# A change to a kernel

A Trainium2 kernel in raw Bass. Each change is traced through the code before it is run; then its result is given, and at the end why.

## The inputs

From the reference program:

~~~python
kernel_name = 'mk_seq_postln_d1_jaxref_r8_047b36'
_drawn_inputs = setup_inputs
def setup_inputs(seed: int=0):
    np.random.seed(seed)
    _w = jnp.asarray
    def _L0_attn_setup():
        import jax, jax.numpy as jnp
        import numpy as np
        B, T, C = (4, 256, 128)
        NH = 16
        HS = C // NH
        key = jax.random.key(seed)
        k1, k2, k3, k4, k5 = jax.random.split(key, 5)
        s_in = 1.0 / np.sqrt(C)
        x = jax.random.normal(k1, (B, T, C), dtype=jnp.float32)
        w_attn = jax.random.normal(k2, (C, 3 * C), dtype=jnp.float32) * s_in
        b_attn = jnp.zeros((3 * C,), dtype=jnp.float32)
        w_proj = jax.random.normal(k3, (C, C), dtype=jnp.float32) * s_in
        b_proj = jnp.zeros((C,), dtype=jnp.float32)
        return {'x': x, 'w_attn': w_attn, 'b_attn': b_attn, 'w_proj': w_proj, 'b_proj': b_proj}
    _L0_attn_in = _L0_attn_setup()
    def _L0_ffn_setup():
        import jax, jax.numpy as jnp
        import numpy as np
        DIM = 128
        def _reference_tuple_inner(x, W_r, W_k, W_v, mu_r, mu_k):
            B, T, C = x.shape
            x_prev = jnp.concatenate([jnp.zeros((B, 1, C), x.dtype), x[:, :-1, :]], axis=1)
            xr = mu_r * x + (1.0 - mu_r) * x_prev
            xk = mu_k * x + (1.0 - mu_k) * x_prev
            r = jax.nn.sigmoid(jnp.einsum('btc,dc->btd', xr, W_r))
            k = jnp.einsum('btc,dc->btd', xk, W_k)
            k_act = jnp.square(jax.nn.relu(k))
            out = r * jnp.einsum('btc,dc->btd', k_act, W_v)
            new_state = x[:, -1, :]
            return (out, new_state)
        key = jax.random.key(seed)
        ks = jax.random.split(key, 6)
        B, T, C = (8, 256, DIM)
        x = jax.random.normal(ks[0], (B, T, C), dtype=jnp.float32)
        s = 1.0 / np.sqrt(C)
        W_r = jax.random.uniform(ks[1], (C, C), jnp.float32, -s, s)
        W_k = jax.random.uniform(ks[2], (C, C), jnp.float32, -s, s)
        W_v = jax.random.uniform(ks[3], (C, C), jnp.float32, -s, s)
        mu_r = jax.random.uniform(ks[4], (C,), jnp.float32)
        mu_k = jax.random.uniform(ks[5], (C,), jnp.float32)
        return {'x': x, 'W_r': W_r, 'W_k': W_k, 'W_v': W_v, 'mu_r': mu_r, 'mu_k': mu_k}
    _L0_ffn_in = _L0_ffn_setup()
    _d = {'L0_attn_x': _L0_attn_in['x'], 'L0_attn_w_attn': _L0_attn_in['w_attn'], 'L0_attn_b_attn': _L0_attn_in['b_attn'], 'L0_attn_w_proj': _L0_attn_in['w_proj'], 'L0_attn_b_proj': _L0_attn_in['b_proj'], 'L0_ffn_W_r': _L0_ffn_in['W_r'], 'L0_ffn_W_k': _L0_ffn_in['W_k'], 'L0_ffn_W_v': _L0_ffn_in['W_v'], 'L0_ffn_mu_r': _L0_ffn_in['mu_r'], 'L0_ffn_mu_k': _L0_ffn_in['mu_k']}
    _x0 = _d['L0_attn_x']
    _d['L0_attn_x'] = jax.random.normal(jax.random.fold_in(jax.random.key(seed), 1), (8, 512, 128), dtype=_x0.dtype)
    del _x0
    return _d
def setup_inputs(seed=0):
    import zlib
    import numpy as np
    out = dict(_drawn_inputs(seed))
    spreads = {'L0_attn_b_attn': (0.0, 0.1), 'L0_attn_b_proj': (0.0, 0.1)}
    factors = {'L0_ffn_W_r': 3.02, 'L0_ffn_mu_r': 6.064}
    for name, (base, spread) in spreads.items():
        noise = np.random.default_rng([zlib.crc32(name.encode()), seed]).standard_normal(out[name].shape)
        drawn = base * np.exp(spread * noise) if base else spread * noise
        out[name] = jnp.asarray(drawn.astype(out[name].dtype))
    for name, factor in factors.items():
        out[name] = (out[name] * factor).astype(out[name].dtype)
    return out
~~~

## The kernel

This version passes the check below. Parts that the changes do not touch are left out, as marked.

~~~python
from contextlib import ExitStack
import concourse.bass as bass
from concourse import mybir
F32 = mybir.dt.float32
BF16 = mybir.dt.bfloat16
U32 = mybir.dt.uint32
ALU = mybir.AluOpType
ACT = mybir.ActivationFunctionType
P = 128
NB, T, C = 8, 512, 128
NH = 16
HD = C // NH
NT = T // P
# ... lines 14 to 17 left out
Q_PARTS = (0, 0, 0, 1, 1, 2)
K_PARTS = (0, 1, 2, 0, 1, 0)
BANDS = 8
MAX_BAND, MAX_STEP = len(Q_PARTS), 32
SIDES = 2
STACKED = NH // SIDES
HALFROWS = P // SIDES
GROUPS = 4
BATCHES = GROUPS // 2
BLK = 64
NBLK = T // BLK
VW = 32
EX_TILES = ((0,), (7, 1), (6, 2), (5, 3), (4,))
MX_TILES = ((7,), (6, 0), (5, 1), (4, 2), (3,))
UNITS = SIDES * len(EX_TILES)
STEPS = GROUPS * UNITS
# ... lines 34 to 39 stand in the diff
ACT_AT = {"xT": -38, "q": -34, "k": -31, "q_mid": -31, "k_mid": -28, "v": -22, "norm1": 66, "norm1b": 66, "x1T": 70, "kT": 72, "r": 74}
DVE_AT = {"Y0": 37, "Y0b": 38, "Y1": 54, "Y1b": 55, "ynT": 57, "add1": 60, "stats1": 60,
          "stats1b": 62, "gated": 80, "stats2": 89, "stats2b": 87}
# ... lines 43 to 61 stand in the diff
SHARED_USES = shared_uses()
def wait(eng, sem, value):
    if value > 0:
        eng.wait_ge(sem, value)
def block_kernel(nc, x, w_attn, b_attn, w_proj, b_proj, W_r, W_k, W_v, mu_r, mu_k, out):
    with ExitStack() as ctx:
        def sb(name, shape, dt=F32):
            return ctx.enter_context(nc.sbuf_tensor(name, shape, dt))
        def sem(name):
            return ctx.enter_context(nc.semaphore(name))
        ident = sb("ident", [P, P])
        mask_wide = sb("mask_wide", [P, T])
# ... lines 74 to 79 stand in the diff
        w_q = sb("w_q", [P, C])
        w_k = sb("w_k", [P, C])
        w_o = sb("w_o", [P, C])
        w_ffn = sb("w_ffn", [P, 3, C])
        w_ffnT = sb("w_ffnT", [P, 3, C])
        w_mix = sb("w_mix", [P, 5, C])
        b_q = sb("b_q", [P, 1])
        b_k = sb("b_k", [P, 1])
        b_v = sb("b_v", [P, 1])
        b_v_wide = sb("b_v_wide", [P, P])
        b_o = sb("b_o", [P, C])
# ... lines 91 to 95 left out
        x_in = [sb(f"x_in{i}", [P, NT, C]) for i in range(2)]
        x_res = [sb(f"x_res{i}", [P, NT, C]) for i in range(2)]
        xT = sb("xT", [P, T])
        q_part = sb("q_part", [P, 3, T], BF16)
        k_part = sb("k_part", [P, 3, T], BF16)
        q_full = sb("q_full", [P, T])
        k_full = sb("k_full", [P, T])
        q_rest = sb("q_rest", [P, T])
        k_rest = sb("k_rest", [P, T])
        q_st = [sb(f"q_st{i}", [P, STACKED, T], BF16) for i in range(2)]
        k_st = [sb(f"k_st{i}", [P, STACKED, T], BF16) for i in range(2)]
        vals = [sb(f"vals{i}", [P, STACKED, NBLK, VW]) for i in range(2)]
        ynT = sb("ynT", [P, T])
        h1 = sb("h1", [P, NT, C])
        x1 = sb("x1", [P, NT, C])
        x1T = sb("x1T", [P, 1 + T])
# ... lines 112 to 114 left out
        gated = sb("gated", [P, NT, C])
# ... lines 116 to 127 left out
        m_max = [sb(f"m_max{i}", [P, SIDES, NBLK]) for i in range(2)]
        masked = [sb(f"masked{i}", [P, T]) for i in range(4)]
        m_part = sb("m_part", [P, SIDES, 2, NBLK], BF16)
        m_turn = [sb(f"m_turn{i}", [P, 32], BF16) for i in range(2)]
        probs = [sb(f"probs{i}", [P, 2, UNITS * T]) for i in range(2)]
        y_rows = [sb(f"y_rows{i}", [P, T // 32, VW]) for i in range(2)]
        yn_rows = sb("yn_rows", [P, T // 32, BATCHES, 2 * HD])
        rden = [sb(f"rden{i}", [P, T // 32, 2]) for i in range(2)]
        def bank_of(name):
            return ctx.enter_context(nc.psum_tensor(name, [P, T], F32))
        mx_ps = [bank_of(f"mx_ps{i}") for i in range(MX_BANKS)]
        ex_ps = [bank_of(f"ex_ps{i}") for i in range(EX_BANKS)]
        pv_ps = bank_of("pv_ps")
        sh_ps = bank_of("sh_ps")
        head_ps = dict(zip(AHEAD_OF_ALL, (sh_ps, ex_ps[0], ex_ps[1], pv_ps, ex_ps[2], sh_ps)))
        w_in_loaded, w_loaded = sem("w_in_loaded"), sem("w_loaded")
# ... lines 144 to 150 stand in the diff
        rows_stacked = [sem(f"rows_stacked{i}") for i in range(2)]
        mx_full, mx_read = sem("mx_full"), sem("mx_read")
        ex_full, exp_done = sem("ex_full"), sem("exp_done")
        m_hi, m_parts, m_turned = sem("m_hi"), sem("m_parts"), sem("m_turned")
        pv_done, y_turned, rden_done = sem("pv_done"), sem("y_turned"), sem("rden_done")
        yn_done, yn_turned = sem("yn_done"), sem("yn_turned")
        sh_full, sh_read = sem("sh_full"), sem("sh_read")
        head_full = {name: sem(f"{name}_full") for name in AHEAD_OF_ALL}
        head_read = {name: sem(f"{name}_read") for name in AHEAD_OF_ALL}
        high = [sem("q_high"), sem("k_high")]
        mid = [sem("q_mid"), sem("k_mid")]
        low = [sem("q_low"), sem("k_low")]
        rested = [sem("q_rested"), sem("k_rested")]
# ... lines 164 to 186 left out
        EXPS, MAXIMA = NB * STEPS, NB * STEPS
        def slot_of(g, ab):
            return 4 * (g % 2) + 2 * (g // 2) + ab
        def side_rows(s):
            return slice(s * HALFROWS, (s + 1) * HALFROWS)
# ... lines 192 to 199 left out
        def ex_bank(n):
            return ex_ps[n % EX_BANKS], EX_BANKS
# ... lines 202 to 205 left out
        def wait_full(eng, name, b):
            if b == 0 and name in AHEAD_OF_ALL:
                wait(eng, head_full[name], 1)
                return head_ps[name], head_read[name]
            wait(eng, sh_full, SHARED_USES[b, name])
# ... lines 211 to 217 stand in the diff
        x1T_ps = kv_ps = [mx_ps[0], ex_ps[0]]
        proj_ps = kT_ps = [mx_ps[1], ex_ps[1]]
        r_ps = [mx_ps[2], pv_ps]
        HALF = T // 2
        def half_tiles(half):
            return range(half * NT // 2, (half + 1) * NT // 2)
        def half_cols(half):
# ... lines 225 to 244 stand in the diff
                for ab in range(2):
                    rows = q_st[b % 2][MAX_BAND::MAX_STEP, slot_of(g, ab), :].rearrange("r (i e q) -> r i e q", e=2, q=32)
                    for e in range(2):
                        first = (2 * ab + e) * 32
                        sp.dma_start(rows[:, :, e, :], turned[first:first + 32, :]
                                     ).then_inc(rows_stacked[g % 2], 16)
            def load_residual(b):
                wait(sp, x1_done, (b - 1) * NT)
                sp.dma_start(x_res[b % 2][:, :, :], x_d[b]).then_inc(xres_loaded[b % 2], 16)
            def store(b):
# ... lines 255 to 272 stand in the diff
            sp.dma_start(b_v[:, :], b_attn[2 * C:3 * C].rearrange("(p a) -> p a", a=1)).then_inc(vecs_loaded, 16)
            sp.dma_start(b_o[:, :], b_proj.partition_broadcast(P)).then_inc(vecs_loaded, 16)
            for i, m in enumerate((mu_r, mu_k)):
                sp.dma_start(mu[i][:, :], m.rearrange("(p a) -> p a", a=1)).then_inc(vecs_loaded, 16)
# ... lines 277 to 283 stand in the diff
                stack_maxima(b, 1)
# ... lines 285 to 295 stand in the diff
                if b + 2 < NB:
                    wait_read(sp, "xT", b)
                    sp.dma_start(x_in[b % 2][:, :, :], x_d[b + 2]).then_inc(xin_loaded[b % 2], 16)
                if b + 1 < NB:
                    load_residual(b + 1)
                    stack_maxima(b + 1, 0)
            store(NB - 2)
            for half in range(2):
                tiles = half_tiles(half)
                sp.wait_ge(o_done, LAST * NT + tiles.stop)
                sp.dma_start(out_d[LAST][:, tiles.start:tiles.stop, :], o_sb[:, tiles.start:tiles.stop, :]
                             ).then_inc(stored, 16)
            sp.wait_ge(stored, 16 * (NB + 1))
        @block.tensor
        def _(pe):
            mm = pe.matmul
# ... lines 312 to 316 left out
            def transpose4(name, b, src):
                ps, full = bank(name, b)
                for t in range(NT):
                    last = pe.transpose(ps[:, t * P:(t + 1) * P], src(t), ident[:, :])
                last.then_inc(full, 1)
            def x_transposed(b):
                wait(pe, xin_loaded[b % 2], (b // 2 + 1) * 16)
                transpose4("xT", b, lambda t: x_in[b % 2][:, t, :])
# ... lines 325 to 358 left out
            def logits(n):
# ... lines 360 to 370 left out
                for j in tiles:
                    w = T - j * BLK
                    for ab in range(2):
                        slot = slot_of(g, ab)
                        last = mm(ps[half_rows(ab), at:at + w], k_st[par][side_rows(s), slot, j * BLK:(j + 1) * BLK],
# ... lines 376 to 379 left out
            def weighted_values(b, h, i, groups=(0, 1)):
                B, (k, j) = b * BATCHES + h, PV_ORDER[i]
                wait(pe, exp_done, (2 * B + groups[-1]) * UNITS + SIDES * (k + 1))
                if i == 0:
                    wait(pe, y_turned, B)
                    if h == 0:
                        wait_read(pe, "v", b)
                for gp in groups:
                    for s in range(SIDES):
                        c, at = 2 * s + gp, prob_col(k, s, j)
                        last = mm(pv_ps[c * VW:(c + 1) * VW, j * BLK:T], vals[b % 2][:, 2 * c + h, j, :],
                                  probs[B % 2][:, gp, at:at + T - j * BLK],
                                  start=i == 0, stop=i == NBLK - 1, skip_group_check=True)
                if i == NBLK - 1 and groups[-1] == 1:
                    last.then_inc(pv_done, 1)
            def project(b):
                wait(pe, yn_turned, b + 1)
                ps, full = bank("proj", b)
                for t in range(NT):
                    last = mm(ps[:, t * P:(t + 1) * P], ynT[:, t * P:(t + 1) * P], w_o[:, :], start=True, stop=True)
                last.then_inc(full, 1)
            def x1_transposed(b):
                wait(pe, x1_done, b * NT + NT)
                transpose4("x1T", b, lambda t: x1[:, t, :])
            def key_products(ps, cols):
                mm(ps, w_mix[:, 0, :], x1T[:, 1 + cols.start:1 + cols.stop], start=True, stop=False)
                return mm(ps, w_mix[:, 1, :], x1T[:, cols], start=False, stop=True)
            def gate_products(ps, t):
                mm(ps, x1T[:, 1 + t * P:1 + (t + 1) * P], w_mix[:, 2, :], start=True, stop=False)
# ... lines 409 to 418 stand in the diff
                last.then_inc(full, 1)
            def ffn_out(b):
                wait(pe, kact_done, b + 1)
                ps, full = bank("kv", b)
                for t in range(NT):
# ... lines 424 to 454 stand in the diff
                if n < EXPS:
                    logits(n)
                    while issued < min(MAXIMA, n + LEAD + 1 + AHEAD.get(n % STEPS, 0)):
                        maxima(issued)
# ... lines 459 to 487 stand in the diff
                    last = mm(proj_ps[half][:, in_bank(t)], ynT[:, t * P:(t + 1) * P], w_o[:, :], start=True, stop=True)
                last.then_inc(proj_half, 1)
            for half in range(2):
                pe.wait_ge(x1_done, LAST * NT + half_tiles(half).stop)
                for t in half_tiles(half):
                    last = pe.transpose(x1T_ps[half][:, in_bank(t)], x1[:, t, :], ident[:, :])
                last.then_inc(x1T_half, 1)
            for half in range(2):
                pe.wait_ge(x1T_copied, half + 1)
                key_products(kT_ps[half][:, 0:HALF], half_cols(half)).then_inc(kT_half, 1)
                for t in half_tiles(half):
                    last = gate_products(r_ps[half][:, in_bank(t)], t)
                last.then_inc(r_half, 1)
            for half in range(2):
                pe.wait_ge(kact_half, half + 1)
                for t in half_tiles(half):
                    last = mm(kv_ps[half][:, in_bank(t)], kact[:, t * P:(t + 1) * P], w_mix[:, 4, :],
# ... lines 505 to 507 left out
        def _(act):
            def copy(name, b, dst, cols=T):
                ps, read = wait_full(act, name, b)
                act.activation(dst, ps[:, 0:cols], ACT.Copy).then_inc(read, 1)
            def exps(n):
                G, u = divmod(n, UNITS)
                B, gp = divmod(G, 2)
                s, tiles = ex_unit(u)
                if gp == 0 and u == 0:
                    wait(act, pv_done, B - 1)
                wait(act, ex_full, n + 1)
                w = sum(T - j * BLK for j in tiles)
                act.activation(probs[B % 2][:, gp, u * T:u * T + w], ex_bank(n)[0][:, 0:w], ACT.Exp, scale=SCALE
                               ).then_inc(exp_done, 1)
            q_and_k = (("q", q_part, q_rest, b_q, q_full), ("k", k_part, k_rest, b_k, k_full))
            def highs(i, b):
                name, part, _, bias, full = q_and_k[i]
                wait(act, (q_stacked, k_stacked)[i], b * (Q_DMAS, K_DMAS)[i])
                ps, read = wait_full(act, name, b)
                act.activation(part[:, 0, :], ps[:, :], ACT.Identity, bias=bias[:, 0:1]).then_inc(high[i], 1)
                if b > 0:
# ... lines 529 to 538 stand in the diff
                ps, read = wait_full(act, "v", b)
                for ab in range(2):
                    dst = vals[b % 2][half_rows(ab), :, :, ab * HD:(ab + 1) * HD].rearrange("p n j d -> p j n d")
                    src = ps[half_rows(ab), :].rearrange("p (j n d) -> p j n d", j=NBLK, d=HD)
                    last = act.activation(dst, src, ACT.Copy)
                last.then_inc(read, 1)
            def x1_columns(b):
                if b > 0:
                    wait_full(act, "kT", b - 1)
                    wait_full(act, "r", b - 1)
                copy("x1T", b, x1T[:, 1:1 + T])
            def attention_normed(b, tiles):
                wait(act, h2_done, b)
                wait(act, shift_ready[0], b + 1)
                for t in tiles:
                    act.activation(x1[:, t, :], h1[:, t, :], ACT.Identity, scale=rstd[0][:, t:t + 1],
                                   bias=shift[0][:, t:t + 1]).then_inc(x1_done, 1)
            def rectify(b):
                ps, read = wait_full(act, "kT", b)
                wait(act, kact_done, b)
                act.activation(relu[:, :], ps[:, :], ACT.Relu).then_inc(read, 1)
            def gates(b):
                if b > 0:
                    wait_read(act, "kv", b - 1)
# ... lines 563 to 574 stand in the diff
            act.wait_ge(consts_g, 12)
# ... lines 576 to 599 stand in the diff
                act.activation(x1T[:, 1 + half * HALF:1 + (half + 1) * HALF], x1T_ps[half][:, 0:HALF], ACT.Copy
                               ).then_inc(x1T_copied, 1)
            for half in range(2):
                tiles, cols = half_tiles(half), half_cols(half)
                act.wait_ge(kT_half, half + 1)
                act.activation(relu[:, cols], kT_ps[half][:, 0:HALF], ACT.Relu).then_inc(relu_half, 1)
                act.wait_ge(r_half, half + 1)
                act.activation(gate[:, tiles.start:tiles.stop, :],
                               r_ps[half][:, 0:HALF].rearrange("p (t c) -> p t c", c=C), ACT.Tanh, scale=0.5
                               ).then_inc(gate_half, 1)
        @block.vector
        def _(dve):
            def reduce_maxima(m):
# ... lines 613 to 617 left out
                at = 0
                for i in tiles:
                    n = (i + 1) * BLK
                    last = dve.tensor_tensor_reduce(
# ... lines 622 to 624 left out
                    at += n
                last.then_inc(mx_read, 1)
# ... lines 627 to 629 left out
                dve.transpose(m_turn[G % 2][:, :], m_part[:, :, :, :].rearrange("p s a i -> p (s a i)")
                              ).then_inc(m_turned, 1)
            def first_rests(i):
                name, part, rest, bias = (("q", q_part, q_rest, b_q), ("k", k_part, k_rest, b_k))[i]
                wait(dve, high[i], 1)
# ... lines 635 to 640 stand in the diff
                dve.transpose(y_rows[B % 2][:, :, :].rearrange("p k e -> p (k e)"), pv_ps[:, :]).then_inc(y_turned, 1)
            def shares(B):
                wait(dve, y_turned, B + 1)
                wait(dve, yn_done, B - 1)
                dve.reciprocal(rden[B % 2][:, :, :], y_rows[B % 2][:, :, 2 * HD:2 * HD + 2]).then_inc(rden_done, 1)
            def attention_turned(b):
                wait(dve, yn_done, (b + 1) * BATCHES)
                if b > 0:
                    wait_full(dve, "proj", b - 1)
                dve.transpose(ynT[:, :], yn_rows[:, :, :, :].rearrange("p k h e -> p (k h e)")).then_inc(yn_turned, 1)
# ... lines 651 to 654 left out
            def attention_added(b):
                wait(dve, xres_ready, b + 1)
                wait(dve, x1_done, b * NT)
                ps, read = wait_full(dve, "proj", b)
                dve.tensor_tensor(h1[:, :, :], ps[:, :].rearrange("p (t c) -> p t c", t=NT), x_res[b % 2][:, :, :],
                                  ALU.add).then_inc(read, 1)
            def attention_statistics(b, tiles):
                wait_read(dve, "proj", b)
                statistics(0, b, h1, tiles)
            def ffn_gated(b):
                wait(dve, h2_done, b)
                ps, read = wait_full(dve, "kv", b)
                wait_read(dve, "r", b)
                dve.scalar_tensor_tensor(out=gated[:, :, :], in0=gate[:, :, :], scalar=1.0,
                                         in1=ps[:, :].rearrange("p (t c) -> p t c", t=NT),
                                         op0=ALU.add, op1=ALU.mult).then_inc(read, 1)
# ... lines 671 to 701 stand in the diff
                if rest == 0 and 1 <= G <= NB * GROUPS:
# ... lines 703 to 729 stand in the diff
            dve.wait_ge(yn_done, NB * BATCHES - 1)
            wait_full(dve, "proj", LAST - 1)
            for half in range(2):
                here = slice(half * T // 64, (half + 1) * T // 64)
                dve.transpose(y[:, here, :].rearrange("p k e -> p (k e)"), pv_ps[:, half_cols(half)]).then_inc(y_half, 1)
                dve.wait_ge(y_half, half + 1)
                dve.reciprocal(rden_last[:, here, :], y[:, here, 2 * HD:2 * HD + 2]).then_inc(rden_half, 1)
                dve.wait_ge(rden_half, half + 1)
                dve.tensor_tensor(yn_rows[:, here, BATCHES - 1, :].rearrange("p k (a d) -> p k a d", d=HD),
                                  y[:, here, 0:2 * HD].rearrange("p k (a d) -> p k a d", d=HD),
# ... lines 740 to 786 left out
        def _(pool):
            def parts(G):
                wait(pool, mx_read, (G + 1) * UNITS)
                wait(pool, m_turned, G)
                m = m_max[G % 2]
                pool.tensor_copy(m_part[:, :, 0, :], m[:, :, :]).then_inc(m_hi, 1)
                wait(pool, m_hi, G + 1)
                pool.tensor_tensor(m_part[:, :, 1, :], m[:, :, :], m_part[:, :, 0, :], ALU.subtract
                                   ).then_inc(m_parts, 1)
# ... lines 796 to 869 left out
            for ab in range(2):
# ... lines 871 to 873 left out
                pool.wait_ge(mask_ready, 2 + ab)
            pool.memset(behind[:, :, :], 0.0).then_inc(mask_ready, 1)
            pool.wait_ge(mask_ready, 4)
            for ab in range(2):
                here = behind[half_rows(ab), :, :]
                pool.affine_select(out=here, in_=here, compare_op=ALU.is_ge, fill=MASKED, base=0,
                                   pattern=[[0, 2], [1, BLK]], channel_multiplier=-1).then_inc(mask_ready, 1)
                pool.wait_ge(mask_ready, 5 + ab)
            pool.memset(vals[0][:, :, :, :], 0.0).then_inc(consts_g, 1)
            pool.wait_ge(consts_g, 6)
            ones_columns(0, 6)
            pool.memset(k_st[1][:, :, :].bitcast(U32), 0).then_inc(consts_g, 1)
            pool.memset(vals[1][:, :, :, :], 0.0).then_inc(consts_g, 1)
            pool.wait_ge(consts_g, 10)
            ones_columns(1, 10)
            pool.memset(exponent[:, :], -0.5).then_inc(consts_g, 1)
# ... lines 890 to 895 stand in the diff
                                   ).then_inc(weights_mixed, 1)
            pool.wait_ge(weights_mixed, 2)
            wait_read(pool, "wT", 0)
            for k, (w, share) in enumerate(((1, mu[1]), (1, mu_rest[1]), (0, mu[0]), (0, mu_rest[0]))):
                pool.tensor_scalar(w_mix[:, k, :], w_ffnT[:, w, :], share[:, 0:1], None, ALU.mult
# ... lines 901 to 933 stand in the diff
                    tiles = half_tiles(half)
                    here = slice(tiles.start, tiles.stop)
                    pool.wait_ge(mean_var[i], tiles.stop)
                    pool.tensor_scalar(var_eps[i][:, here], mv[i][:, here, 1], EPS, None, ALU.add
                                       ).then_inc(var_ready[i], 1)
                    pool.wait_ge(var_ready[i], LAST + half + 1)
# ... lines 940 to 959 left out
~~~

## The check

Each version is built for the chip and then run in the instruction-level simulator with its race detector on. The run must end, and the outputs must be finite and agree with the reference within bounds. A version can fail by a data race, a semaphore race, a deadlock, NaN or inf, wrong values, a read of memory that it has not written, or a refusal by the build. The simulator fills memory that was never written with NaN and refuses most reads of bytes that still belong to an earlier tile.

## Change 1, to the kernel above

~~~diff
--- before.py
+++ after.py
@@ -34,6 +34,8 @@
 PV_ORDER = ((0, 0), (1, 1), (1, 7), (2, 2), (2, 6), (3, 3), (3, 5), (4, 4))
 LEAD = 20
 MX_BANKS, EX_BANKS = 3, 3
+IDLE = (5, 2, 16)
+WT_AT = 8
 AHEAD = {0: 0, 32: 1, 33: 1, 34: 3, 35: 3, 36: -1}
 PV_AT = {4: (0, 1), 6: (2, 3), 8: (4, 5), 10: (6, 7)}
 PE_AT = {"xT": -38, "q": -35, "k": -32, "v": -25, "proj": 59, "x1T": 69, "kT": 72, "r": 72, "kv": 78}
@@ -43,19 +45,31 @@
 POOL_AT = {"q_rest": -33, "k_rest": -30, "q_low": -29, "k_low": -27, "yn0": 39, "yn1": 56, "residual": 1,
            "deviations1": 64, "squares": 72, "add2": 83, "deviations2": 91, "norm2": 93}
 BEHIND = 80
+PE_END = {"proj": 59, "x1T": 69, "kT": 72, "r": 72, "kv": 78}
+ACT_END = {"norm1": 66, "norm1b": 66, "x1T": 70, "kT": 72, "r": 74}
+DVE_END = {"Y0": 37, "Y0b": 38, "Y1": 54, "Y1b": 55, "ynT": 57, "add1": 60, "stats1": 60, "stats1b": 62, "gated": 80,
+           "stats2": 89, "stats2b": 87}
+POOL_END = {"yn0": 39, "yn1": 56, "residual": 1, "deviations1": 64, "squares": 72, "add2": 83, "deviations2": 91,
+            "norm2": 93}
+PV_END = {2: (0, 1), 4: (2, 3, 4), 6: (5, 6, 7)}
+PV_LAST = {13: (0,), 15: (1, 2), 17: (3, 4), 19: (5, 6), 20: (7,)}
+TABLES = {"PE": (PE_AT, PE_END), "ACT": (ACT_AT, ACT_END), "DVE": (DVE_AT, DVE_END), "POOL": (POOL_AT, POOL_END)}
 GROUP_AT = {"parts": 0, "turn": 2}
 SHARED = tuple(PE_AT)
 AHEAD_OF_ALL = ("xT", "q", "k", "v", "wT", "bp")
-def due(table, name, n):
-    s, rest = divmod(n - table[name], STEPS)
-    first = 1 if table[name] < 0 else 0
-    last = NB - 2 if table[name] > STEPS else NB - 1
+def due(engine, name, n):
+    at, end = TABLES[engine]
+    last = NB - 2 if at[name] > STEPS else NB - 1
+    if name in end and n == last * STEPS + end[name]:
+        return last
+    s, rest = divmod(n - at[name], STEPS)
+    first, last = (0, last - 1) if name in end else (1, last)
     return s if rest == 0 and first <= s <= last else None
 def shared_uses():
     at = {}
     for step in range(NB * STEPS + BEHIND):
         for name in SHARED:
-            s = due(PE_AT, name, step)
+            s = due("PE", name, step)
             if s is not None:
                 at[s, name] = len(at) + 1
     return at
@@ -74,6 +88,7 @@
         ident_b = sb("ident_b", [P, BLK], BF16)
         behind = sb("behind", [P, 2, BLK])
         behind_b = sb("behind_b", [P, 2, BLK], BF16)
+        idle = sb("idle", [P, T], BF16)
         neg_one = sb("neg_one", [2 * NH, T], BF16)
         zero_b = sb("zero_b", [2 * NH, T], BF16)
         w_in = sb("w_in", [P, 3 * C])
@@ -144,7 +159,7 @@
         b_qk_loaded, vecs_loaded = sem("b_qk_loaded"), sem("vecs_loaded")
         xin_loaded = [sem(f"xin_loaded{i}") for i in range(2)]
         xres_loaded = [sem(f"xres_loaded{i}") for i in range(2)]
-        consts_g, consts_v = sem("consts_g"), sem("consts_v")
+        consts_g, consts_v, idle_ready = sem("consts_g"), sem("consts_v"), sem("idle_ready")
         mask_ready, weights_mixed = sem("mask_ready"), sem("weights_mixed")
         ones_stacked = [sem(f"ones_stacked{i}") for i in range(2)]
         q_stacked, k_stacked = sem("q_stacked"), sem("k_stacked")
@@ -211,7 +226,7 @@
             return sh_ps, sh_read
         def wait_read(eng, name, b):
             if b == 0 and name in AHEAD_OF_ALL:
-                wait(eng, head_read[name], 1)
+                wait(eng, head_read[name], 2 if name == "xT" else 1)
             else:
                 wait(eng, sh_read, SHARED_USES[b, name])
         LAST = NB - 1
@@ -225,20 +240,25 @@
             return slice(half * HALF, (half + 1) * HALF)
         def in_bank(t):
             return slice(t * P % HALF, t * P % HALF + P)
+        def load_bias(eng, i, bias):
+            natural = b_attn[i * C:(i + 1) * C].rearrange("(s j d a) -> s d j a", s=SIDES, d=HD, a=1)
+            for s in range(SIDES):
+                eng.dma_start(bias[side_rows(s), :], natural[s],
+                              allow_slow_non_contiguous=True).then_inc(b_qk_loaded, 16)
+        def stack(eng, which, part, b):
+            par = b % 2
+            if part == 0:
+                wait(eng, exp_done, (b - 1) * STEPS)
+                if which == 0 and b > 0:
+                    eng.dma_start(q_st[par][MAX_BAND::MAX_STEP, :, :], zero_b[:, :]).then_inc(q_stacked, 16)
+            st, part_of, sem_of = ((q_st[par], q_part, q_stacked), (k_st[par], k_part, k_stacked))[which]
+            wait(eng, (high, mid, low)[part][which], b + 1)
+            for band, band_part in enumerate((Q_PARTS, K_PARTS)[which]):
+                if band_part == part:
+                    eng.dma_start(st[band::BANDS, :, :], part_of[:, part, :]).then_inc(sem_of, 16)
         block = ctx.enter_context(nc.Block())
         @block.sync
         def _(sp):
-            def stack(which, part, b):
-                par = b % 2
-                if part == 0:
-                    wait(sp, exp_done, (b - 1) * STEPS)
-                if which == 0 and part == 0:
-                    sp.dma_start(q_st[par][MAX_BAND::MAX_STEP, :, :], zero_b[:, :]).then_inc(q_stacked, 16)
-                st, part_of, sem_of = ((q_st[par], q_part, q_stacked), (k_st[par], k_part, k_stacked))[which]
-                wait(sp, (high, mid, low)[part][which], b + 1)
-                for band, band_part in enumerate((Q_PARTS, K_PARTS)[which]):
-                    if band_part == part:
-                        sp.dma_start(st[band::BANDS, :, :], part_of[:, part, :]).then_inc(sem_of, 16)
             def stack_maxima(b, g):
                 wait(sp, m_turned, b * GROUPS + g + 1)
                 turned = m_turn[g % 2]
@@ -255,18 +275,14 @@
                 wait(sp, o_done, b * NT + NT)
                 sp.dma_start(out_d[b], o_sb[:, :, :]).then_inc(stored, 16)
             sp.dma_start(x_in[0][:, :, :], x_d[0]).then_inc(xin_loaded[0], 16)
-            sp.dma_start(w_in[:, :], w_attn).then_inc(w_in_loaded, 16)
-            for i, bias in enumerate((b_q, b_k)):
-                natural = b_attn[i * C:(i + 1) * C].rearrange("(s j d a) -> s d j a", s=SIDES, d=HD, a=1)
-                for s in range(SIDES):
-                    sp.dma_start(bias[side_rows(s), :], natural[s],
-                                 allow_slow_non_contiguous=True).then_inc(b_qk_loaded, 16)
+            load_bias(sp, 0, b_q)
+            sp.wait_ge(consts_v, 1)
+            sp.wait_ge(consts_g, 4)
+            sp.dma_start(q_st[0][MAX_BAND::MAX_STEP, :, :], zero_b[:, :]).then_inc(q_stacked, 16)
             sp.wait_ge(consts_g, 5)
             sp.dma_start(k_st[0][MAX_BAND::MAX_STEP, :, :], neg_one[:, :]).then_inc(ones_stacked[0], 16)
-            sp.wait_ge(consts_v, 1)
             for part in range(3):
-                for which in range(2):
-                    stack(which, part, 0)
+                stack(sp, 0, part, 0)
             for w, wd in enumerate((W_r, W_k, W_v)):
                 sp.dma_start(w_ffn[:, w, :], wd).then_inc(w_loaded, 16)
             sp.dma_start(w_o[:, :], w_proj).then_inc(w_loaded, 16)
@@ -277,7 +293,7 @@
             sp.dma_start(x_in[1][:, :, :], x_d[1]).then_inc(xin_loaded[1], 16)
             sp.wait_ge(consts_g, 9)
             sp.dma_start(k_st[1][MAX_BAND::MAX_STEP, :, :], neg_one[:, :]).then_inc(ones_stacked[1], 16)
-            sp.wait_ge(consts_v, 4)
+            sp.wait_ge(consts_v, 6)
             stack_maxima(0, 0)
             load_residual(0)
             for b in range(NB):
@@ -285,11 +301,11 @@
                 if b + 1 < NB:
                     for part in range(2):
                         for which in range(2):
-                            stack(which, part, b + 1)
+                            stack(sp, which, part, b + 1)
                 stack_maxima(b, 2)
                 if b + 1 < NB:
                     for which in range(2):
-                        stack(which, 2, b + 1)
+                        stack(sp, which, 2, b + 1)
                 if b >= 2:
                     store(b - 2)
                 stack_maxima(b, 3)
@@ -409,10 +425,14 @@
                 return mm(ps, x1T[:, t * P:(t + 1) * P], w_mix[:, 3, :], start=False, stop=True)
             def ffn_in(b):
                 wait_read(pe, "x1T", b)
+                if b == 0:
+                    pe.wait_ge(weights_mixed, 7)
                 ps, full = bank("kT", b)
                 key_products(ps[:, :], slice(0, T)).then_inc(full, 1)
             def ffn_gate(b):
                 wait_read(pe, "x1T", b)
+                if b == 0:
+                    pe.wait_ge(weights_mixed, 7)
                 ps, full = bank("r", b)
                 for t in range(NT):
                     last = gate_products(ps[:, t * P:(t + 1) * P], t)
@@ -424,31 +444,37 @@
                     last = mm(ps[:, t * P:(t + 1) * P], kact[:, t * P:(t + 1) * P], w_mix[:, 4, :],
                               start=True, stop=True)
                 last.then_inc(full, 1)
+            def idle_products(n, bank_of_idle):
+                for _ in range(n):
+                    mm(bank_of_idle[:, :], idle[:, 0:P], idle[:, :], start=True, stop=True)
+            pe.wait_ge(idle_ready, 1)
+            idle_products(IDLE[0], mx_ps[0])
             pe.wait_ge(consts_g, 2)
             x_transposed(0)
+            idle_products(IDLE[1], mx_ps[0])
             pe.wait_ge(consts_v, 3)
             queries(0)
             keys(0)
             values(0)
+            idle_products(IDLE[2], mx_ps[0])
             pe.wait_ge(ones_stacked[0], 16)
-            for m in range(MX_BANKS):
+            for m in range(WT_AT):
                 maxima(m)
             pe.wait_ge(w_loaded, 64)
             ps, full = bank("wT", 0)
             for w in range(3):
                 last = pe.transpose(ps[:, w * P:(w + 1) * P], w_ffn[:, w, :], ident[:, :])
             last.then_inc(full, 1)
-            pe.wait_ge(consts_v, 5)
+            pe.wait_ge(consts_v, 7)
             wait_read(pe, "xT", 0)
             ps, full = bank("bp", 0)
             mm(ps[:, 0:C], b_v_wide[:, :], w_o[:, :], start=True, stop=True).then_inc(full, 1)
-            for m in range(MX_BANKS, LEAD):
+            for m in range(WT_AT, LEAD):
                 maxima(m)
             issued = LEAD
             pe.wait_ge(ones_stacked[1], 16)
             pe.wait_ge(consts_g, 14)
-            pe.wait_ge(weights_mixed, 7)
-            pe.wait_ge(consts_v, 7)
+            pe.wait_ge(consts_v, 5)
             for name in AHEAD_OF_ALL[1:]:
                 wait_read(pe, name, 0)
             for n in range(EXPS + BEHIND):
@@ -459,29 +485,31 @@
                         issued += 1
                 for at, parts in PV_AT.items():
                     B, rest = divmod(n - at, UNITS * 2)
-                    if rest == 0 and 1 <= B < NB * BATCHES:
+                    if rest == 0 and 1 <= B < NB * BATCHES - 1:
                         for i in parts:
                             weighted_values((B - 1) // BATCHES, (B - 1) % BATCHES, i)
-                if (b := due(PE_AT, "xT", n)) is not None:
+                for i in PV_END.get(n - EXPS + 2 * UNITS, ()):
+                    weighted_values(LAST, 0, i)
+                for i in PV_LAST.get(n - EXPS + 2 * UNITS, ()):
+                    weighted_values(LAST, 1, i)
+                if (b := due("PE", "xT", n)) is not None:
                     x_transposed(b)
-                if (b := due(PE_AT, "q", n)) is not None:
+                if (b := due("PE", "q", n)) is not None:
                     queries(b)
-                if (b := due(PE_AT, "k", n)) is not None:
+                if (b := due("PE", "k", n)) is not None:
                     keys(b)
-                if (b := due(PE_AT, "v", n)) is not None:
+                if (b := due("PE", "v", n)) is not None:
                     values(b)
-                if (b := due(PE_AT, "proj", n)) is not None:
+                if (b := due("PE", "proj", n)) is not None:
                     project(b)
-                if (b := due(PE_AT, "x1T", n)) is not None:
+                if (b := due("PE", "x1T", n)) is not None:
                     x1_transposed(b)
-                if (b := due(PE_AT, "kT", n)) is not None:
+                if (b := due("PE", "kT", n)) is not None:
                     ffn_in(b)
-                if (b := due(PE_AT, "r", n)) is not None:
+                if (b := due("PE", "r", n)) is not None:
                     ffn_gate(b)
-                if (b := due(PE_AT, "kv", n)) is not None:
+                if (b := due("PE", "kv", n)) is not None:
                     ffn_out(b)
-            for i in range(NBLK):
-                weighted_values(LAST, 1, i)
             for half in range(2):
                 pe.wait_ge(ynT_half, half + 1)
                 for t in half_tiles(half):
@@ -529,10 +557,7 @@
                     act.activation(full[:, :], ps[:, :], ACT.Identity, bias=bias[:, 0:1]).then_inc(read, 1)
             def mids(i, b):
                 name, part, rest, _, _ = q_and_k[i]
-                if b > 0:
-                    wait(act, rested[i], b)
-                else:
-                    wait_read(act, name, b)
+                wait(act, rested[i], b)
                 act.activation(part[:, 1, :], rest[:, :], ACT.Copy).then_inc(mid[i], 1)
             def values(b):
                 wait(act, pv_done, (b - 1) * BATCHES)
@@ -563,12 +588,16 @@
                 ps, read = wait_full(act, "r", b)
                 act.activation(gate[:, :, :], ps[:, :].rearrange("p (t c) -> p t c", t=NT), ACT.Tanh, scale=0.5
                                ).then_inc(read, 1)
-            copy("xT", 0, xT[:, :])
+            act.dma_start(w_in[:, :], w_attn).then_inc(w_in_loaded, 16)
+            load_bias(act, 1, b_k)
+            ps, read = wait_full(act, "xT", 0)
+            act.activation(xT[:, 0:HALF], ps[:, 0:HALF], ACT.Copy).then_inc(read, 1)
             act.wait_ge(b_qk_loaded, 64)
             highs(0, 0)
             highs(1, 0)
-            mids(0, 0)
-            mids(1, 0)
+            act.wait_ge(consts_g, 5)
+            for part in range(3):
+                stack(act, 1, part, 0)
             act.wait_ge(consts_g, 8)
             values(0)
             copy("wT", 0, w_ffnT[:, :, :].rearrange("p w c -> p (w c)"), 3 * C)
@@ -576,24 +605,24 @@
             for n in range(EXPS + BEHIND):
                 if n < EXPS:
                     exps(n)
-                if (b := due(ACT_AT, "xT", n)) is not None:
+                if (b := due("ACT", "xT", n)) is not None:
                     copy("xT", b, xT[:, :])
                 for i, name in enumerate(("q", "k")):
-                    if (b := due(ACT_AT, name, n)) is not None:
+                    if (b := due("ACT", name, n)) is not None:
                         highs(i, b)
-                    if (b := due(ACT_AT, f"{name}_mid", n)) is not None:
+                    if (b := due("ACT", f"{name}_mid", n)) is not None:
                         mids(i, b)
-                if (b := due(ACT_AT, "v", n)) is not None:
+                if (b := due("ACT", "v", n)) is not None:
                     values(b)
-                if (b := due(ACT_AT, "norm1", n)) is not None:
+                if (b := due("ACT", "norm1", n)) is not None:
                     attention_normed(b, (0, 1))
-                if (b := due(ACT_AT, "norm1b", n)) is not None:
+                if (b := due("ACT", "norm1b", n)) is not None:
                     attention_normed(b, (2, 3))
-                if (b := due(ACT_AT, "x1T", n)) is not None:
+                if (b := due("ACT", "x1T", n)) is not None:
                     x1_columns(b)
-                if (b := due(ACT_AT, "kT", n)) is not None:
+                if (b := due("ACT", "kT", n)) is not None:
                     rectify(b)
-                if (b := due(ACT_AT, "r", n)) is not None:
+                if (b := due("ACT", "r", n)) is not None:
                     gates(b)
             for half in range(2):
                 act.wait_ge(x1T_half, half + 1)
@@ -635,6 +664,14 @@
                 ps, read = wait_full(dve, name, 0)
                 dve.scalar_tensor_tensor(out=rest[:, :], in0=ps[:, :], scalar=bias[:, 0:1], in1=part[:, 0, :],
                                          op0=ALU.add, op1=ALU.subtract).then_inc(read, 1)
+            def first_mids(i):
+                name, part, rest = (("q", q_part, q_rest), ("k", k_part, k_rest))[i]
+                wait_read(dve, name, 0)
+                dve.tensor_copy(part[:, 1, :], rest[:, :]).then_inc(mid[i], 1)
+            def first_lows(i):
+                part, rest = ((q_part, q_rest), (k_part, k_rest))[i]
+                dve.wait_ge(mid[i], 1)
+                dve.tensor_tensor(part[:, 2, :], rest[:, :], part[:, 1, :], ALU.subtract).then_inc(low[i], 1)
             def sums_turned(B):
                 wait(dve, pv_done, B + 1)
                 wait(dve, yn_done, B - 1)
@@ -671,31 +708,35 @@
             def ffn_statistics(b, tiles):
                 wait(dve, h2_done, b + 1)
                 statistics(1, b, h2, tiles)
+            dve.memset(idle[:, :].bitcast(U32), 0).then_inc(idle_ready, 1)
             dve.memset(q_st[0][:, :, :].bitcast(U32), 0).then_inc(consts_v, 1)
             dve.wait_ge(w_in_loaded, 16)
             for i, w in enumerate((w_q, w_k)):
                 dve.tensor_copy(w[:, :].rearrange("p (s d j) -> p s d j", s=SIDES, d=HD),
                                 w_in[:, i * C:(i + 1) * C].rearrange("p (s j d) -> p s d j", s=SIDES, d=HD)
                                 ).then_inc(consts_v, 1)
+            ps, read = wait_full(dve, "xT", 0)
+            dve.tensor_copy(xT[:, HALF:T], ps[:, HALF:T]).then_inc(read, 1)
             dve.wait_ge(b_qk_loaded, 64)
-            first_rests(0)
-            first_rests(1)
-            for i, (part, rest) in enumerate(((q_part, q_rest), (k_part, k_rest))):
-                dve.wait_ge(mid[i], 1)
-                dve.tensor_tensor(part[:, 2, :], rest[:, :], part[:, 1, :], ALU.subtract).then_inc(low[i], 1)
-            dve.memset(q_st[1][:, :, :].bitcast(U32), 0).then_inc(consts_v, 1)
-            dve.wait_ge(vecs_loaded, 64)
-            dve.tensor_copy(b_v_wide[:, :], b_v[:, 0:1].to_broadcast([P, P])).then_inc(consts_v, 1)
-            dve.wait_ge(mask_ready, 6)
+            for i in range(2):
+                first_rests(i)
+                first_mids(i)
+            for i in range(2):
+                first_lows(i)
             for half in range(2):
                 last = dve.tensor_copy(ident_b[half_rows(half), :], ident[half_rows(half), half * BLK:(half + 1) * BLK])
             last.then_inc(consts_v, 1)
+            dve.wait_ge(mask_ready, 6)
             dve.tensor_copy(behind_b[:, :, :], behind[:, :, :]).then_inc(consts_v, 1)
+            dve.memset(q_st[1][:, :, :].bitcast(U32), 0).then_inc(consts_v, 1)
             for n in range(-LEAD, EXPS + BEHIND):
                 m = n + LEAD
                 if m < MAXIMA:
                     reduce_maxima(m)
-                if m == UNITS:
+                if m == WT_AT - 2:
+                    dve.wait_ge(vecs_loaded, 64)
+                    dve.tensor_copy(b_v_wide[:, :], b_v[:, 0:1].to_broadcast([P, P])).then_inc(consts_v, 1)
+                if m == UNITS + 2:
                     ps, read = wait_full(dve, "bp", 0)
                     dve.tensor_tensor(b_out[:, :], ps[:, 0:C], b_o[:, :], ALU.add).then_inc(read, 1)
                 G, rest = divmod(m + 1 - GROUP_AT["turn"], UNITS)
@@ -703,27 +744,27 @@
                     maxima_turned(G - 1)
                 if n < 0:
                     continue
-                if (b := due(DVE_AT, "Y0", n)) is not None:
+                if (b := due("DVE", "Y0", n)) is not None:
                     sums_turned(b * BATCHES)
-                if (b := due(DVE_AT, "Y0b", n)) is not None:
+                if (b := due("DVE", "Y0b", n)) is not None:
                     shares(b * BATCHES)
-                if (b := due(DVE_AT, "Y1", n)) is not None:
+                if (b := due("DVE", "Y1", n)) is not None:
                     sums_turned(b * BATCHES + 1)
-                if (b := due(DVE_AT, "Y1b", n)) is not None:
+                if (b := due("DVE", "Y1b", n)) is not None:
                     shares(b * BATCHES + 1)
-                if (b := due(DVE_AT, "ynT", n)) is not None:
+                if (b := due("DVE", "ynT", n)) is not None:
                     attention_turned(b)
-                if (b := due(DVE_AT, "add1", n)) is not None:
+                if (b := due("DVE", "add1", n)) is not None:
                     attention_added(b)
-                if (b := due(DVE_AT, "stats1", n)) is not None:
+                if (b := due("DVE", "stats1", n)) is not None:
                     attention_statistics(b, (0, 1))
-                if (b := due(DVE_AT, "stats1b", n)) is not None:
+                if (b := due("DVE", "stats1b", n)) is not None:
                     attention_statistics(b, (2, 3))
-                if (b := due(DVE_AT, "gated", n)) is not None:
+                if (b := due("DVE", "gated", n)) is not None:
                     ffn_gated(b)
-                if (b := due(DVE_AT, "stats2", n)) is not None:
+                if (b := due("DVE", "stats2", n)) is not None:
                     ffn_statistics(b, (0, 1))
-                if (b := due(DVE_AT, "stats2b", n)) is not None:
+                if (b := due("DVE", "stats2b", n)) is not None:
                     ffn_statistics(b, (2, 3))
             y, rden_last = y_rows[(NB * BATCHES - 1) % 2], rden[(NB * BATCHES - 1) % 2]
             dve.wait_ge(pv_done, NB * BATCHES)
@@ -890,6 +931,7 @@
             pool.memset(x1T[:, 0:1], 0.0).then_inc(consts_g, 1)
             for k, factor in enumerate((-0.5, 1.0 / C)):
                 pool.memset(factors[:, :, k], factor).then_inc(consts_g, 1)
+            parts(0)
             pool.wait_ge(vecs_loaded, 64)
             for i in range(2):
                 pool.tensor_scalar(mu_rest[i][:, :], mu[i][:, :], -1.0, 1.0, ALU.mult, ALU.add
@@ -901,33 +943,32 @@
                                    ).then_inc(weights_mixed, 1)
             pool.tensor_scalar(w_mix[:, 4, :], w_ffnT[:, 2, :], 0.5, None, ALU.mult).then_inc(weights_mixed, 1)
             pool.wait_ge(consts_g, 16)
-            parts(0)
             wait_read(pool, "bp", 0)
             for n in range(2 * UNITS - LEAD - 1, EXPS + BEHIND):
                 G, rest = divmod(n + LEAD + 1 - GROUP_AT["parts"], UNITS)
                 if rest == 0 and 2 <= G <= NB * GROUPS:
                     parts(G - 1)
-                if (b := due(POOL_AT, "deviations2", n)) is not None:
+                if (b := due("POOL", "deviations2", n)) is not None:
                     deviations(1, b)
-                if (b := due(POOL_AT, "norm2", n)) is not None:
+                if (b := due("POOL", "norm2", n)) is not None:
                     ffn_normed(b)
-                if (b := due(POOL_AT, "residual", n)) is not None:
+                if (b := due("POOL", "residual", n)) is not None:
                     residual_biased(b)
                 for i, name in enumerate(("q", "k")):
-                    if (b := due(POOL_AT, f"{name}_rest", n)) is not None:
+                    if (b := due("POOL", f"{name}_rest", n)) is not None:
                         rests(i, b)
                 for i, name in enumerate(("q", "k")):
-                    if (b := due(POOL_AT, f"{name}_low", n)) is not None:
+                    if (b := due("POOL", f"{name}_low", n)) is not None:
                         lows(i, b)
-                if (b := due(POOL_AT, "yn0", n)) is not None:
+                if (b := due("POOL", "yn0", n)) is not None:
                     normalise(b * BATCHES)
-                if (b := due(POOL_AT, "yn1", n)) is not None:
+                if (b := due("POOL", "yn1", n)) is not None:
                     normalise(b * BATCHES + 1)
-                if (b := due(POOL_AT, "deviations1", n)) is not None:
+                if (b := due("POOL", "deviations1", n)) is not None:
                     deviations(0, b)
-                if (b := due(POOL_AT, "squares", n)) is not None:
+                if (b := due("POOL", "squares", n)) is not None:
                     squares(b)
-                if (b := due(POOL_AT, "add2", n)) is not None:
+                if (b := due("POOL", "add2", n)) is not None:
                     ffn_added(b)
             for i in range(2):
                 for half in range(2):
~~~

### Trace

1. Hunks in order.
   - `IDLE`, `WT_AT`, the `*_END`, `PV_END`, `PV_LAST` tables and a new `due`.
   - New SBUF tile `idle`, 1 KiB per partition, and semaphore `idle_ready`.
   - `wait_read` for first `xT` becomes 2.
   - `stack` and `load_bias` take an engine. The first k stacking, `w_in` and `b_k` move to the ACT queue.
   - `consts_v` is renumbered, and `weights_mixed` moves into `ffn_in`/`ffn_gate`.
   - Idle matmuls go into `mx_ps[0]`. The last two value sums are rescheduled.
   - ACT and DVE each copy half of `xT` from `sh_ps`. First mids go to DVE. Pool's `parts(0)` moves up.

2. Does `due` change any date? STEPS = 4·10 = 40 and EXPS = 320. For `proj` at 59, `last` = 6. Step 6·40+59 = 299 returns 6, and the remaining range is 0..5. Each END entry equals its AT entry, so trips 0, 3 and last are dated as before. Names below zero are absent from END and keep first = 1.

3. Are `consts_v` values still matched?
   - DVE now counts `q_st[0]` 1, `w_q` 2, `w_k` 3, `ident_b` 4, `behind_b` 5, `q_st[1]` 6, `b_v_wide` 7.
   - SP waits 6 before work on `q_st[1]`. PE waits 3 for queries, 7 for `bp`, and 5 before the main loop. Each number covers its buffer.

4. `ident_b` now precedes `dve.wait_ge(mask_ready, 6)`. Is `ident` written? DVE earlier passes `wait_full(dve, "xT", 0)`. That increment comes from PE transposes behind `pe.wait_ge(consts_g, 2)`, the same gate under which PE reads `ident`. The order is transitive.

5. First stacking.
   - SP zeroes rows 6::32 of `q_st[0]` after `consts_v` 1 and `consts_g` 4. Which Pool memset is the fourth is left out.
   - Bands 0..5 step by 8 and never meet residue 6.
   - ACT stacks k after `consts_g` 5, the same gate SP uses for `k_st[0]`. Parts wait on `high`, `mid` and `low`. DVE produces the last two and needs nothing from ACT beyond `highs`.
   - The six `k_stacked` DMAs keep the total. SP's batch 1 stacking waits `high[1]` ≥ 2, and `highs(1,1)` waits `b * K_DMAS`, so increments from two queues stay ordered.
   - `b_qk_loaded` gets two 16s from each queue, and both readers wait for all 64.

6. First rests, mids, lows. `first_rests` waits `high`, reads the bank and increments `head_read`. `first_mids` waits that 1 and writes part 1. `first_lows` waits `mid` ≥ 1. Same-engine reads after writes have waits, so the DRAIN warning in the Trainium skill's vector engine page is met. ACT's `mids` is only dated from b = 1, where `rested[i]` ≥ 1 applies.

7. Does the start-up hang?
   - PE issues maxima 0..7, then `wT`, then waits `consts_v` 7.
   - DVE makes number 7 after `reduce_maxima(6)`, already fed, and after `vecs_loaded` 64. SP issues those loads after part 2, which waits only `low`.
   - `bp` follows. DVE takes it after m = 12, which PE issues after `bp`.
   - `parts(0)` needs `mx_read` 10, reached at m = 9. `maxima_turned(0)` is at m = 11. The weights are mixed later on Pool and gate PE only at steps 72. No cycle appears.

8. Idle products: `idle` is zeroed before `idle_ready` 1. Operands are bf16, [128,128] and [128,512], and the output is one 2 KiB bank. PE alone writes `mx_ps[0]`, and nobody reads it until `mx_full` from a maxima. The Trainium skill says matmuls start and complete in program order. The start flag inside `maxima` is left out.

9. End sums.
   - The general loop now stops at B = 14, serving sums 0..13.
   - Sum 14 runs at n = 302, 304, 306. Its last wait is 290+10 = 300. `y_turned` 14 comes from step 294.
   - Sum 15 starts at n = 313 with exp 312 and `y_turned` 15. DVE does that at 317, needing `pv_done` 15 (PE step 306) and `yn_done` 13. Between 303 and 317 DVE awaits nothing PE issues after 313.
   - Waits 314, 316, 318, 320 fall at n = 315, 317, 319, 320, after the matching logits. `pv_done` reaches 16.

10. The removed wait on `weights_mixed` guarded `w_mix`. `ffn_in(0)` and `ffn_gate(0)` both regain the 7, and `ffn_out` comes later in PE order.

11. The split `xT` copy. ACT issues `act.activation(xT[:, 0:HALF], ps[:, 0:HALF], ACT.Copy)` and DVE issues `dve.tensor_copy(xT[:, HALF:T], ps[:, HALF:T])`.
    - `head_ps["xT"]` is `sh_ps`, one [128, 512] fp32 bank, so both read one bank on all four quadrants at different columns.
    - Is one ordered after the other? ACT waits only `xT` full. DVE waits that too, plus `w_in_loaded`, which the ACT queue's DMA raises before ACT's copy. No semaphore runs from either copy to the other, and both increment `head_read["xT"]` afterwards.
    - The destination columns are disjoint, and PE's wait for 2 is sound. The bytes therefore do not race, but the bank is shared.

12. The Trainium skill's PSUM page says ScalarE-read with VectorE-read on one bank and quadrant collides even at disjoint columns, raising `PSUM_COLLISION` and usually returning wrong data. Elsewhere at start-up the same pair is ordered: `first_rests` has `wait(dve, high[i], 1)` before reading the bank that `highs` reads.

13. Weighing. Semaphore totals, start-up order and tail sums close. What stays open is step 11: one xT full semaphore can release both copies, so they may overlap with nothing between them. The remaining doubt is whether the detector counts two reads of a bank as a conflict. The expected first failure is an unordered PSUM bank access on `sh_ps` at the first `xT` copy.

Verdict before the run: it fails with a data race (chance of passing: 42 in 100).

### Result

The version failed with a data race.

~~~text
PsumBankConflict: PSUM bank conflict (core 0): Activation READ(sh_ps) and the earlier DVE READ(sh_ps) both use PSUM bank 7, partitions 0-31, and nothing orders them: the earlier instruction is DVE instruction #5 and engine Activation is only synchronized with DVE instructions through #1.
Prior Instruction I-5949 : DVE TensorCopy wait:S[xT_full]>=1 out=[dt.float32@xT_set+256:[[512, 128], [1, 256]]] in=[dt.float32@sh_ps_set+256:[[512, 128], [1, 256]]]  update:S[xT_read]++1
Current Instruction I-5007 : ACT Activation wait:S[xT_full]>=1 out=[dt.float32@xT_set:[[512, 128], [1, 256]]] in=[dt.float32@sh_ps_set:[[512, 128], [1, 256]], 0, 1, 0] func=ActivationFunctionType.Copy  update:S[xT_read]++1
~~~

## Trying a fix

Steps 11 and 12 found this fault. The DVE read of `sh_ps` at `+256` and the Activation read at its start are the two half copies in bank 7. Both wait only for `S[xT_full]>=1`, so the repair tried here orders one read after the other.

~~~diff
--- before.py
+++ after.py
@@ -717,4 +717,5 @@
                                 ).then_inc(consts_v, 1)
             ps, read = wait_full(dve, "xT", 0)
+            wait(dve, read, 1)
             dve.tensor_copy(xT[:, HALF:T], ps[:, HALF:T]).then_inc(read, 1)
             dve.wait_ge(b_qk_loaded, 64)
~~~

Only ACT's copy can supply the first `xT_read` increment, because DVE's own comes after the new wait. DVE then raises it to 2, which PE already awaits. ACT's copy needs nothing that DVE makes after this point, so no cycle arises, and both engines keep their halves. The other first reads of one bank by both engines are ordered by `high`. The remaining risk is a hidden second fault, such as the left-out Pool counts behind `consts_g` 4. Chance of passing: 77 in 100.

The patched version passed the check.

The run confirms that `wait(dve, read, 1)` orders the two reads of `sh_ps`, and the check found no second fault behind them; the patched version was not run on a chip. The patch cures the fault. It keeps both half copies on their engines but gives up their overlap. Transposing one half into `pv_ps`, which `head_ps` first gives to `v`, could keep the overlap; no run tested that.

## Why change 1 failed

PSUM accesses by two engines must be ordered by bank and quadrant, two reads included; disjoint columns do not help. The rule comes from the check's message and the Trainium skill's PSUM page. Before the change, `copy("xT", 0, xT[:, :])` let ACT alone read the bank for the first `xT`.

A chip would be harmed if the copies overlap: by that page's measurements such reads mostly return wrong data. This kernel on a chip: not run.

The trace in hindsight. The forecast was right. Steps 11 and 12 decided it. Step 11 is false where it says of `w_in_loaded` "which the ACT queue's DMA raises before ACT's copy": that DMA is only issued before the copy, and its completion is not ordered with it. The finding does not depend on this. These counts hold on recounting: 40 steps, 320 exps, `consts_v` 7, last value sums at n = 313, 315, 317, 319, 320. The result settles the doubt in step 13: the detector does count two reads of a bank. Steps 4, 5 and 8 leaned on left-out lines for `ident`, the fourth Pool memset, `K_DMAS` and the start flag in `maxima`; the patched version passed with those lines as they are.

To carry over. When a change lets two engines access PSUM with nothing ordering them, as when one engine's read is split between ScalarE and VectorE, check that the accesses lie in different banks (or quadrants) or order them with a semaphore, two reads included; disjoint columns of one bank do not suffice.
